# A change to a kernel

A Trainium2 kernel in raw Bass. Each change is traced through the code before it is run; then its result is given, and at the end why.

## The inputs

From the reference program:

~~~python
kernel_name = 'mk_xattn_ffn_d4_seqx_r8_1cff67'
~~~

The reference program's inputs, by name, type and shape:

~~~text
x: float32 [2, 256, 512]
ctx_4096: float32 [2, 512, 512]
mask_BxSxS2_ff0: float32 [2, 256, 512]
mask_SxS2_bk0: bool [256, 512]
L0_xattn_wq: float32 [512, 4096]
L0_xattn_wk: float32 [512, 1024]
L0_xattn_wv: float32 [512, 1024]
L0_xattn_wo: float32 [4096, 512]
L0_ffn_w12: float32 [1024, 512]
L0_ffn_b12: float32 [1024]
L0_ffn_w3: float32 [512, 512]
L0_ffn_b3: float32 [512]
L1_xattn_Wq: float32 [1536, 512]
L1_xattn_Wk: float32 [384, 512]
L1_xattn_Wv: float32 [384, 512]
L1_xattn_Wo: float32 [512, 1536]
L1_ffn_W_base: float32 [512, 512]
L1_ffn_b_base: float32 [512]
L1_ffn_W_router: float32 [8, 512]
L1_ffn_b_router: float32 [8]
L1_ffn_lora_A: float32 [8, 512, 16]
L1_ffn_lora_B: float32 [8, 16, 512]
L2_xattn_Wq: float32 [512, 4096]
L2_xattn_Wk: float32 [512, 512]
L2_xattn_Wv: float32 [512, 512]
L2_xattn_Wo: float32 [4096, 512]
L2_ffn_A: float32 [64, 16, 512]
L2_ffn_B: float32 [64, 512, 16]
L2_ffn_Wr: float32 [64, 512]
L3_xattn_w_q: float32 [512, 512]
L3_xattn_w_k: float32 [128, 512]
L3_xattn_w_v: float32 [128, 512]
L3_xattn_w_out: float32 [512, 512]
L3_ffn_W1: float32 [2048, 512]
L3_ffn_b1: float32 [2048]
L3_ffn_W2: float32 [512, 2048]
L3_ffn_b2: float32 [512]
~~~

## The kernel

This version passes the check below. Parts that the changes do not touch are left out, as marked.

~~~python
from contextlib import ExitStack
import numpy as np
import concourse.bass as bass
from concourse import mybir
ALU = mybir.AluOpType
ACT = mybir.ActivationFunctionType
AX = mybir.AxisListType
F32 = mybir.dt.float32
F32R = mybir.dt.float32r
BF16 = mybir.dt.bfloat16
U8 = mybir.dt.uint8
P = 128
B, SQ, SK, D = 2, 256, 512, 512
T = B * SQ
C = B * SK
DK = D // P
TT = T // P
HG = 4
NEG = -3.0e38
F32_MAX = 3.4028234663852886e38
MAGIC = 12582912.0
FFN_H = 2048
KB = 1024
class Layer:
    def __init__(self, name, groups, hd, self_keys, kv_every, rope):
        self.name, self.groups, self.hd, self.kv_every, self.rope = name, groups, hd, kv_every, rope
        self.self_keys = self_keys
        self.keys = SK + (SQ if self_keys else 0)
        self.kt = self.keys // P
        self.parts = 3 if self_keys else 2
        self.kv_tiles = 3 * self.parts
        self.kv_hi = 2 * self.parts
        self.pieces = [(0, 4), (4, 2)] if self_keys else [(0, 4)]
        self.scale = float(hd) ** -0.5
L0 = Layer("l0", 8, 128, False, 1, True)
L1 = Layer("l1", 4, 96, True, 1, False)
L2 = Layer("l2", 8, 128, True, 2, False)
TILES = 2 * B * HG
# ... lines 39 to 45 stand in the diff
        base = nc.sbuf_base
        base = base() if callable(base) else base
        base = (base + 31) // 32 * 32
        def at(name, shape, dt, kb):
            return nc.alloc_sbuf_tensor_at(name, shape, dt, offset=base + int(kb * KB))
        def sem(name):
            return ctx.enter_context(nc.semaphore(name))
        x = at("x", [P, TT, D], F32, 0)
        xn = at("xn", [P, TT, D], F32, 8)
        xT = [at("xT_hi", [P, DK, T], F32R, 16), at("xT_lo", [P, DK, T], F32R, 24)]
        cT = [at("cT_hi", [P, DK, C], F32R, 32), at("cT_lo", [P, DK, C], F32R, 48)]
        W = {"q": [at("wq_hi", [P, 4, 512], F32R, 64), at("wq_lo", [P, 4, 512], F32R, 72)],
             "o": [at("wo_hi", [P, 4, 512], F32R, 80), at("wo_lo", [P, 4, 512], F32R, 88)],
             "kv": [at("wkv_hi", [P, 4, 256], F32R, 96), at("wkv_lo", [P, 4, 256], F32R, 100)]}
        raw_big = at("raw_big", [P, 4, 512], F32, 104)
        raw_kv = at("raw_kv", [P, 4, 256], F32, 112)
        RAW = {"q": raw_big, "o": raw_big, "kv": raw_kv}
        ident = at("ident", [P, P], F32, 116)
# ... lines 64 to 69 left out
        nmax = at("nmax", [P, TILES], F32, 116.8125)
        rsum = at("rsum", [P, TILES], F32, 116.875)
        rinv = at("rinv", [P, TILES], F32, 116.9375)
        R0 = 117.5
# ... lines 74 to 76 left out
        def attention_space(l):
            s = Space()
            o = R0
            def take(name, shape, dt):
                nonlocal o
                size = int(np.prod(shape[1:])) * 4
                a = at(f"{l.name}_{name}", shape, dt, o)
                o += size / KB
                return a
            s.q = [take("q_hi", [P, HG, T], F32R), take("q_lo", [P, HG, T], F32R)]
            s.k = [take("k_hi", [P, B, l.keys], F32R), take("k_lo", [P, B, l.keys], F32R)]
            s.v = [take("v_hi", [P, B, l.kt, P], F32R), take("v_lo", [P, B, l.kt, P], F32R)]
            s.pt = [[take(f"pt{i}_{n}", [P, l.kt, SQ], F32R) for n in ("hi", "lo")] for i in range(2)]
            s.ot = [take("ot_hi", [P, HG, T], F32R), take("ot_lo", [P, HG, T], F32R)]
            s.p = take("p", [P, 3, l.keys], F32)
            if l.rope:
                s.cos, s.sin = take("cos", [P, SK], F32), take("sin", [P, SK], F32)
                s.ra, s.rb = take("ra", [P, 2, 512], F32), take("rb", [P, 2, 512], F32)
                s.mask = take("mask", [P, TT, SK], F32)
# ... lines 96 to 115 stand in the diff
        f0_e = at("f0_e", [P, 2, 512], F32, R0 + 3)
        f0_s = at("f0_s", [P, 512], F32, R0 + 7)
        f0_g = at("f0_g", [P, 512], F32, R0 + 9)
        f_h = [at("f_h_hi", [P, 4, T], F32R, R0 + 11), at("f_h_lo", [P, 4, T], F32R, R0 + 19)]
        f1_br = at("f1_br", [P, 8], F32, R0 + 2)
        f1_z = at("f1_z", [P, TT, 8], F32, R0 + 3)
        f1_zs = at("f1_zs", [P, TT, 8], F32, R0 + 3.25)
        f1_c = at("f1_c", [P, TT, 8], F32, R0 + 3.5)
        f1_tau = at("f1_tau", [P, TT], F32, R0 + 3.75)
        f1_w = at("f1_w", [P, TT, 8], F32, R0 + 4)
        f1_h = at("f1_h", [P, TT, P], F32, R0 + 5)
        f1_ht = [at("f1_ht_hi", [P, T], F32R, R0 + 7), at("f1_ht_lo", [P, T], F32R, R0 + 9)]
# ... lines 128 to 168 left out
        ps_s = [ctx.enter_context(nc.psum_tensor(f"ps_s{i}", [P, 2, 512], F32)) for i in range(2)]
        ps_t = [ctx.enter_context(nc.psum_tensor(f"ps_t{i}", [P, 512], F32)) for i in range(3)]
        ps_o = ctx.enter_context(nc.psum_tensor("ps_o", [P, 512], F32))
        ring = [ps_s[0][:, 0, :], ps_s[0][:, 1, :], ps_s[1][:, 0, :], ps_s[1][:, 1, :]]
        s_const = sem("const_in")
        s_x = sem("x_in")
        s_ctx = sem("context_in")
        s_lay = sem("layer_consts_in")
        s_ident = sem("ident_made")
        s_csplit = sem("context_split")
        s_chi = sem("context_hi")
        s_ve = sem("var_eps_ready")
        s_rstd = sem("rstd_ready")
        s_xn = sem("xn_ready")
        w_in = {r: sem(f"w_{r}_in") for r in ("q", "kv", "o")}
        w_rdy = {r: sem(f"w_{r}_split") for r in ("q", "kv", "o")}
        g_full = sem("gemm_tile_full")
        g_hi = sem("gemm_tile_hi_out")
        g_free = sem("gemm_tile_out")
        s_link = sem("dve_chain")
        s_plink = sem("pool_chain")
        s_ra = sem("rotated")
        s_S = sem("scores_ready")
        s_max = sem("max_ready")
        s_exp = sem("probs_ready")
        s_rec = sem("sum_inverse_ready")
        s_scl = [sem("even_probs_normalised"), sem("odd_probs_normalised")]
        s_T = sem("probs_turned")
        s_thi = sem("turned_hi_out")
        s_tlo = sem("turned_lo_out")
        s_pv = sem("attention_out_ready")
        s_ohi = sem("attention_out_hi")
        s_olo = sem("attention_out_lo")
        s_go = sem("tile_taken")
        s_rot = sem("rotation_parts")
        s_swap = sem("halves_swapped")
        s_nat = sem("rows_in")
        s_out = sem("stored")
# ... lines 207 to 212 left out
        def phase(name, **adds):
            START[name] = Start(**counts)
            for k, v in adds.items():
                counts[k] += v
        def attention_counts(l):
            n = l.groups
            kv = n // l.kv_every
            phase(l.name, g=kv * l.kv_tiles + n * 8, hi=kv * l.kv_hi + n * HG, tile=n * TILES,
                  piece=n * TILES * len(l.pieces), unit=n * UNITS, q=n, kv=kv, o=n,
                  ra=n * (HG + 2) if l.rope else 0)
        phase("ln0", g=4, hi=4)
        attention_counts(L0)
        phase("ln1", g=4, hi=4)
        phase("f0", g=8 + 4, hi=0, q=2, o=1)
        phase("ln2", g=4, hi=4)
        attention_counts(L1)
        phase("ln3", g=4, hi=4)
        phase("f1", g=4 + 4 + 1 + 4, hi=1, q=1, kv=1, o=1)
        phase("ln4", g=4, hi=4)
        attention_counts(L2)
# ... lines 233 to 239 stand in the diff
            pe.matmul(o, a[0], b[0], start=start, stop=False)
            pe.matmul(o, a[0], b[1], start=False, stop=False)
            return pe.matmul(o, a[1], b[0], start=False, stop=stop)
        def planes(t, *index):
            return [p[index] for p in t]
        def load(sp, role, n, src, before, parts=P, cols=512, tiles=4):
            if before is not None:
                sp.wait_ge(w_rdy[before[0]], before[1] * 8)
            sp.dma_start(RAW[role][0:parts, 0:tiles, 0:cols], src).then_inc(w_in[role], 16)
        def split(pool, role, n, used, piece, parts=P, cols=512):
            if piece == 0:
                pool.wait_ge(w_in[role], n * 16 + 16)
                if used is not None:
                    pool.wait_ge(g_full, used)
            w = RAW[role][0:parts, piece, 0:cols]
            hi = W[role][0][0:parts, piece, 0:cols]
            lo = W[role][1][0:parts, piece, 0:cols]
            pool.tensor_tensor(hi, w, one[0:parts, 0:1].to_broadcast([parts, cols]), ALU.mult).then_inc(w_rdy[role], 1)
            pool.wait_ge(w_rdy[role], n * 8 + (2 * piece + 1))
            pool.tensor_tensor(lo, w, hi.bitcast(F32), ALU.subtract).then_inc(w_rdy[role], 1)
        def split_all(pool, role, n, used, parts=P, cols=512):
            for piece in range(4):
                split(pool, role, n, used, piece, parts, cols)
        class Norm:
            def __init__(self, i):
                self.i, self.c = i, START[f"ln{i}"]
            def dve(self, e, link):
                if self.c.g:
                    e.wait_ge(g_free, self.c.g)
                for t in range(TT):
                    last = e.bn_stats(st[:, t, :], x[:, t, :])
                link(last)
                for t in range(TT):
                    last = e.bn_aggr(mv[:, t, :], st[:, t, :])
                link(last)
                e.tensor_scalar(veps[:, :], mv[:, :, 1], 1e-5, None, ALU.add).then_inc(s_ve, 1)
# ... lines 276 to 278 left out
                for t in range(TT):
                    e.tensor_scalar(xn[:, t, :], x[:, t, :], mv[:, t, 0:1], rstd[:, t:t + 1],
                                    ALU.subtract, ALU.mult).then_inc(s_xn, 1)
# ... lines 282 to 290 left out
        def turn_pe(e, src, g):
            for d in range(4):
                if g + d > 3:
                    e.wait_ge(g_free, g + d - 3)
                for t in range(TT):
                    mm = e.transpose(ring[(g + d) % 4][:, t * P:(t + 1) * P], src[:, t, d * P:(d + 1) * P], ident[:, :])
                mm.then_inc(g_full, 1)
        def hi_act(e, dst, src, g, scale=1.0):
            e.wait_ge(g_full, g + 1)
            e.activation(dst, src, ACT.Copy, scale=scale).then_inc(g_hi, 1)
        def lo_dve(e, dst, hi, src, hin, scale=1.0):
            e.wait_ge(g_hi, hin + 1)
            if scale == 1.0:
                e.tensor_tensor(dst, src, hi.bitcast(F32), ALU.subtract).then_inc(g_free, 1)
                return
            e.scalar_tensor_tensor(out=dst, in0=src, scalar=scale, in1=hi.bitcast(F32),
                                   op0=ALU.mult, op1=ALU.subtract).then_inc(g_free, 1)
        def turn_act(e, g, hi, dst):
            for d in range(4):
                hi_act(e, dst[0][:, d, :], ring[(g + d) % 4], g + d)
        def turn_dve(e, g, hi, dst):
            for d in range(4):
                lo_dve(e, dst[1][:, d, :], dst[0][:, d, :], ring[(g + d) % 4], hi + d)
        class Attention:
# ... lines 315 to 364 left out
            def pe(self, e):
                l, c, sp = self.l, self.c, self.s
                hd = l.hd
                def body(e, it, last):
                    g0 = self.g_start(it, 0) - l.kv_tiles
                    n = 0
                    e.wait_ge(w_rdy["kv"], it * 8 + (8 * c.kv + 8))
# ... lines 372 to 395 left out
                    for s in range(self.per):
# ... lines 397 to 407 left out
                        def scores(i):
                            u, qt = i // 2, i % 2
# ... lines 410 to 452 left out
            def act(self, e):
                l, c, sp = self.l, self.c, self.s
                hd = l.hd
                def body(e, it, last):
                    g0 = self.g_start(it, 0) - l.kv_tiles
                    h0 = self.hi_start(it, 0) - l.kv_hi
# ... lines 459 to 486 left out
                    for s in range(self.per):
# ... lines 488 to 500 left out
                        for i in range(PIPE):
# ... lines 502 to 511 left out
                            if 0 <= i - 2 < TILES:
                                j = i - 2
                                u, qt = j // 2, j % 2
# ... lines 515 to 523 left out
                            if i < TILES:
                                e.wait_ge(s_max, g * TILES + (c.tile + i + 1))
                                src = sp.p[:, i % 3, :] if l.rope else ps_flat(i)[:, 0:l.keys]
                                e.activation(sp.p[:, i % 3, :], src, ACT.Exp, bias=nmax[:, i:i + 1],
                                             scale=-1.0 if l.rope else 1.0,
                                             accum_out=rsum[:, i:i + 1]).then_inc(s_exp, 1)
                self.loop(e, body)
            def dve(self, e, link):
                l, c, sp = self.l, self.c, self.s
                hd = l.hd
                def body(e, it, last):
                    g0 = self.g_start(it, 0) - l.kv_tiles
                    h0 = self.hi_start(it, 0) - l.kv_hi
                    n = 0
                    ra0 = it * (HG + 2) + c.ra if l.rope else None
                    def rotate(n, gn, r, ra):
# ... lines 540 to 550 left out
                        pt = ring[n % 4]
# ... lines 552 to 581 left out
                    for s in range(self.per):
# ... lines 583 to 595 left out
                        for i in range(PIPE):
# ... lines 597 to 609 left out
                            if i < TILES:
                                b, qt = i // (2 * HG), i % 2
                                e.wait_ge(s_S, g * TILES + (c.tile + i + 1))
                                if l.rope:
# ... lines 614 to 616 left out
                                    e.tensor_tensor_reduce(out=sp.p[:, i % 3, :], in0=ps_s[i % 2][:, 0, :],
                                                           in1=sp.mask[:, 2 * b + qt, :], scale=-1.0, scalar=F32_MAX,
                                                           op0=ALU.add, op1=ALU.min,
                                                           accum_out=nmax[:, i:i + 1]).then_inc(s_max, 1)
# ... lines 621 to 623 left out
                            if 0 <= i - 2 < TILES:
                                j = i - 2
                                u, qt = j // 2, j % 2
                                for m, (k0, nk) in enumerate(l.pieces):
                                    p = j * np_ + m
                                    e.wait_ge(s_thi, g * (TILES * np_) + (c.piece + p + 1))
                                    pt = [a[:, k0:k0 + nk, qt * P:(qt + 1) * P] for a in sp.pt[u % 2]]
# ... lines 631 to 650 left out
        def ring_of(n, c):
            return ring[(c.g + n) % 4]
        def take_bank(e, n, c):
            if c.g + n > 3:
                e.wait_ge(g_free, c.g + n - 3)
            return ring_of(n, c)
        def token_gemm(e, n, c, a, b, kts, width=512):
            for t in range(TT):
                o = take_bank(e, n + t, c)
                for k in kts:
                    mm = passes(e, o[:, 0:width], a(k, t), b(k), k == kts[0], k == kts[-1])
                mm.then_inc(g_full, 1)
        def add_to_x(e, n, c):
            for t in range(TT):
                e.wait_ge(g_full, c.g + n + t + 1)
                e.tensor_tensor(x[:, t, :], ring_of(n + t, c), x[:, t, :], ALU.add).then_inc(g_free, 1)
        def add_row(e, row, link):
            for t in range(TT):
                last = e.tensor_tensor(x[:, t, :], x[:, t, :], row, ALU.add)
            link(last)
        def xT_of(d, t):
            return planes(xT, slice(None), d, slice(t * P, (t + 1) * P))
        c0 = START["f0"]
        s_f0e, s_f0s, s_f0hi, s_f0lo = (sem(f"f0_{n}") for n in ("exp", "bias_negated", "hi", "lo"))
# ... lines 675 to 700 left out
        def f0_act(e):
            for j in range(4):
# ... lines 703 to 706 left out
                e.activation(f0_e[:, j % 2, :], ring_of(2 * j, c0), ACT.Exp, bias=f0_nb[:, j:j + 1],
                             scale=-1.0).then_inc(s_f0e, 1)
                e.wait_ge(g_free, c0.g + 2 * j + 2)
                e.activation(f_h[0][:, j, :], f0_g[:, :], ACT.Copy).then_inc(s_f0hi, 1)
        def f0_dve(e, link):
            e.wait_ge(s_lay, LAY["f0"])
            e.tensor_scalar(f0_nb[:, :], f0_b12[:, :], -1.0, None, ALU.mult).then_inc(s_f0s, 1)
            for j in range(4):
# ... lines 715 to 717 left out
                e.scalar_tensor_tensor(out=f0_s[:, :], in0=ring_of(2 * j, c0), scalar=f0_b12[:, j:j + 1],
                                       in1=f0_e[:, j % 2, :], op0=ALU.add, op1=ALU.mult).then_inc(g_free, 1)
                e.wait_ge(g_full, c0.g + 2 * j + 2)
                e.wait_ge(g_free, c0.g + 2 * j + 1)
                e.scalar_tensor_tensor(out=f0_g[:, :], in0=ring_of(2 * j + 1, c0), scalar=f0_b12[:, 4 + j:5 + j],
                                       in1=f0_s[:, :], op0=ALU.add, op1=ALU.mult).then_inc(g_free, 1)
                e.wait_ge(s_f0hi, j + 1)
                e.tensor_tensor(f_h[1][:, j, :], f0_g[:, :], f_h[0][:, j, :].bitcast(F32),
                                ALU.subtract).then_inc(s_f0lo, 1)
# ... lines 727 to 729 left out
        def f1_sp(e):
# ... lines 731 to 733 left out
            e.dma_start(f_rowb[:, :], A["f1_bb"]).then_inc(s_lay, 16)
            e.dma_start(f1_br[:, :], A["f1_br"]).then_inc(s_lay, 16)
# ... lines 736 to 741 left out
        s_f1h = sem("f1_experts_weighted")
        def f1_pe(e):
            e.wait_ge(w_rdy["kv"], 8 * (c1.kv + 1))
            token_gemm(e, 0, c1, xT_of, lambda k: planes(W["kv"], slice(None), k, slice(0, 136)), range(DK), 136)
            e.wait_ge(w_rdy["q"], 8 * (c1.q + 1))
# ... lines 747 to 753 left out
            e.wait_ge(w_rdy["o"], 8 * (c1.o + 1))
# ... lines 755 to 761 left out
        def f1_dve(e, link):
            e.wait_ge(s_lay, LAY["f1"])
            for t in range(TT):
                e.wait_ge(g_full, c1.g + t + 1)
                e.tensor_tensor(f1_z[:, t, :], ring_of(t, c1)[:, 128:136], f1_br[:, :], ALU.add)
                e.tensor_copy(f1_h[:, t, :], ring_of(t, c1)[:, 0:128]).then_inc(g_free, 1)
            e.wait_ge(g_free, c1.g + 4)
            for t in range(TT):
                last = e.max(f1_zs[:, t, :], f1_z[:, t, :])
# ... lines 771 to 774 left out
            for k in range(8):
                last = e.tensor_scalar(f1_zs[:, :, k:k + 1], f1_c[:, :, k:k + 1], -1.0, 1.0 / (k + 1), ALU.add, ALU.mult)
# ... lines 777 to 780 left out
            for t in range(TT):
                hv = f1_h[:, t, :].rearrange("p (e r) -> p e r", e=8)
                e.tensor_tensor(hv, hv, f1_w[:, t, :].unsqueeze(2).to_broadcast([P, 8, 16]), ALU.mult).then_inc(s_f1h, 1)
# ... lines 784 to 788 left out
        s_f2m, s_f2e = sem("f2_max"), sem("f2_exp")
# ... lines 790 to 801 left out
        def f2_pe(e):
            e.wait_ge(w_rdy["kv"], 8 * (c2.kv + 1))
# ... lines 804 to 809 left out
            for half, role in enumerate(("q", "o")):
                e.wait_ge(w_rdy[role], 8 * ((c2.q, c2.o)[half] + 1))
                token_gemm(e, 1 + 4 * half, c2, xT_of, lambda k: planes(W[role], slice(None), k, slice(None)), range(DK))
            for half in range(2):
                e.wait_ge(g_free, c2.g + 5 + 4 * half)
                turn_pe(e, f2_tok[:, half, :, :], c2.g + 9 + 4 * half)
            e.wait_ge(w_rdy["q"], 8 * (c2.q + 2))
            e.wait_ge(w_rdy["o"], 8 * (c2.o + 2))
# ... lines 818 to 820 left out
        def f2_act(e):
            for t in range(TT):
                e.wait_ge(s_f2m, 1)
                e.activation(f2_g[:, t, :], f2_s[:, t, :], ACT.Exp, bias=f2_nm[:, t:t + 1]).then_inc(s_f2e, 1)
            for half in range(2):
                turn_act(e, c2.g + 9 + 4 * half, c2.hi + 4 * half, f2_h[half])
        def f2_dve(e, link):
            e.wait_ge(g_full, c2.g + 1)
            e.tensor_copy(f2_s[:, :, :].rearrange("p t k -> p (t k)"), ring_of(0, c2)[:, 0:256]).then_inc(g_free, 1)
            e.wait_ge(g_free, c2.g + 1)
            for src, k, dst in ((f2_s, 0, f2_a), (f2_a, 1, f2_b)):
                for t in range(TT):
                    last = e.max(f2_m[:, t, k, :], src[:, t, :])
                link(last)
                for t in range(TT):
                    last = e.match_replace(dst[:, t, :], f2_m[:, t, k, :], src[:, t, :], -F32_MAX)
                link(last)
            e.tensor_scalar(f2_nm[:, :], f2_m[:, :, 0, 0], -1.0, None, ALU.mult).then_inc(s_f2m, 1)
            link(e.tensor_tensor(f2_a[:, :, :], f2_b[:, :, :], f2_s[:, :, :], ALU.not_equal))
            e.wait_ge(s_f2e, TT)
            link(e.tensor_tensor(f2_g[:, :, :], f2_g[:, :, :], f2_a[:, :, :], ALU.mult))
            link(e.tensor_reduce(f2_sum[:, :], f2_g[:, :, :], AX.X, ALU.add))
            link(e.reciprocal(f2_r[:, :], f2_sum[:, :]))
            for t in range(TT):
                last = e.tensor_scalar(f2_g[:, t, :], f2_g[:, t, :], f2_r[:, t:t + 1], 2.0, ALU.mult, ALU.mult)
            link(last)
            for half in range(2):
                for t in range(TT):
                    n = 1 + 4 * half + t
                    e.wait_ge(g_full, c2.g + n + 1)
                    e.tensor_tensor(f2_tok[:, half, t, :].rearrange("p (k r) -> p k r", r=16),
                                    ring_of(n, c2).rearrange("p (k r) -> p k r", r=16),
                                    f2_g[:, t, 32 * half:32 * half + 32].unsqueeze(2).to_broadcast([P, 32, 16]),
                                    ALU.mult).then_inc(g_free, 1)
            for half in range(2):
# ... lines 856 to 862 stand in the diff
            e.wait_ge(g_full, c3.g - 4)
# ... lines 864 to 1020 stand in the diff
        def f3_sp(e):
            e.wait_ge(g_full, cf.g - 4)
            e.dma_start(q_b1[:, :], A["f3_b1"]).then_inc(s_lay, 16)
            for cc in range(8):
                if cc:
                    e.wait_ge(s4["C"], cc)
                e.dma_start(q_nat[:, :], A["f3_w1n"][cc] if cc < 4 else A["f3_w2n"][cc - 4]).then_inc(s_nat, 16)
            for cc in range(8):
                role = "qo"[cc % 2]
                src = A["f3_w1"][cc] if cc < 4 else A["f3_w2"][cc - 4]
                before = ("o", cf.o + cc // 2) if role == "q" else ("q", cf.q + cc // 2 + 1)
                load(e, role, (cf.q if role == "q" else cf.o) + cc // 2, src, before)
# ... lines 1033 to 1047 left out
        def f3_pe(e):
            for cc in range(8):
                e.wait_ge(s4["C"], cc + 1)
# ... lines 1051 to 1077 left out
            e.wait_ge(s4["qx"], DK)
            e.wait_ge(s4["xo"], 1)
            for j in range(HT):
# ... lines 1081 to 1086 left out
                e.wait_ge(w_rdy[role], 8 * ((cf.q, cf.o)[cc % 2] + cc // 2 + 1))
# ... lines 1088 to 1095 left out
            for hb in range(HT):
                cc, role = 4 + hb // 4, "qo"[(hb // 4) % 2]
                e.wait_ge(w_rdy[role], 8 * ((cf.q, cf.o)[cc % 2] + cc // 2 + 1))
                e.wait_ge(s4["lo"], hb + 1)
# ... lines 1100 to 1106 left out
            mm.then_inc(s4["acc"], 1)
        def f3_act(e):
            for cc in range(8):
                e.wait_ge(s4["B"], cc + 1)
                if cc:
                    e.wait_ge(s4["turned"], 2 * cc)
                e.activation(q_int[:, :], q_nat[:, :], ACT.Copy, bias=-MAGIC).then_inc(s4["C"], 1)
                for part in range(2):
# ... lines 1115 to 1117 left out
                    dst = q_w1[:, 2 * part:2 * part + 2, cc * 512:(cc + 1) * 512] if cc < 4 else \
                        q_w2[:, 8 * part:8 * part + 8, (cc - 4) * P:(cc - 3) * P]
                    e.activation(dst, src, ACT.Copy).then_inc(s4["out"], 1)
            e.wait_ge(s_lay, LAY["f3"])
            for j in range(HT):
                e.wait_ge(g_free, cf.g + 3 + 2 * j + 2)
                e.activation(h[:, j, :], h[:, j, :], ACT.Identity, bias=q_b1[:, j:j + 1]).then_inc(s4["bias"], 1)
            e.wait_ge(s4["row"], 2)
            for hb in range(HT):
                if hb >= 4:
                    e.wait_ge(s4["used"], hb - 3)
                e.activation(ho[0][:, hb % 4, :], h[:, hb, :], ACT.Copy, scale=q_mo[:, hb:hb + 1]).then_inc(s4["hi"], 1)
        def f3_dve(e, link):
            e.memset(ones[:, :], 1.0)
            link(e.tensor_copy(identb[:, :], ident[:, :]))
            for cc in range(8):
# ... lines 1134 to 1142 left out
                for a in range(w):
                    v = q_nat[:, a * (2048 // w):(a + 1) * (2048 // w)]
                    last = e.tensor_scalar(v, v, q_cm[:, a:a + 1], MAGIC, ALU.mult, ALU.add)
                link(last)
                e.tensor_scalar(q_nat[:, :], q_nat[:, :], MAGIC + 127.0, MAGIC - 127.0, ALU.min, ALU.max).then_inc(s4["B"], 1)
            def largest(v, tiles):
                e.memset(q_amn[:, :], 0.0)
                link(e.memset(q_amx[:, :], 0.0))
                for j in range(tiles):
                    for row, op in ((q_amx, ALU.max), (q_amn, ALU.min)):
                        last = e.scalar_tensor_tensor(out=row[:, :], in0=v[:, j, :], scalar=q_mi[:, j:j + 1],
                                                      in1=row[:, :], op0=ALU.mult, op1=op)
                    link(last)
                e.scalar_tensor_tensor(out=q_amx[:, :], in0=q_amn[:, :], scalar=-1.0, in1=q_amx[:, :],
                                       op0=ALU.mult, op1=ALU.max).then_inc(s4["row"], 1)
            def make_diag(scales, which):
                for t in range(4):
                    last = e.tensor_scalar(diag4[:, t, :], ident[:, :], scales[:, t:t + 1], None, ALU.mult)
                last.then_inc(s4["diag"], 1)
            def token_scales(g, which):
                e.wait_ge(g_full, cf.g + g + 1)
                e.tensor_reduce(q_tm[:, :], ring_of(g, cf).rearrange("p (t n) -> p t n", t=TT), AX.X, ALU.max).then_inc(g_free, 1)
# ... lines 1165 to 1168 left out
                e.tensor_copy(q_srow[:, :], ring_of(g + 1, cf)).then_inc(g_free, 1)
# ... lines 1170 to 1186 left out
            for d in range(DK):
                for y in range(2):
                    last = e.tensor_scalar(xT[y][:, d, :], xT[y][:, d, :].bitcast(F32), q_mo[:, d:d + 1], None, ALU.mult)
# ... lines 1190 to 1203 left out
            for j in range(0, HT, 4):
                e.wait_ge(s4["bias"], j + 4)
                last = e.tensor_reduce(q_cm[:, j:j + 4], h[:, j:j + 4, :], AX.X, ALU.max, apply_absolute_value=True)
# ... lines 1207 to 1233 left out
        def _(e):
# ... lines 1235 to 1255 left out
        def _(e):
# ... lines 1257 to 1283 left out
        def _(e):
# ... lines 1285 to 1305 left out
            e.wait_ge(g_free, START["l3"].g)
# ... lines 1307 to 1310 left out
        def _(e):
            e.wait_ge(s_ctx, 16)
            for d in range(DK):
                e.activation(cT[0][:, d, :], craw[:, d, :], ACT.Copy).then_inc(s_chi, 1)
# ... lines 1315 to 1331 left out
        def _(e):
            links = [0]
            def link(ins):
                links[0] += 1
                ins.then_inc(s_link, 1)
                e.wait_ge(s_link, links[0])
# ... lines 1338 to 1359 left out
def _layout(i):
    import numpy as np
    def k_tiles(w):
        return w.reshape(-1, 128, w.shape[1]).transpose(1, 0, 2)
# ... lines 1364 to 1384 left out
    a["l2_wkv"] = np.concatenate([groups(i["L2_xattn_Wk"], 4), groups(i["L2_xattn_Wv"], 4)], -1)
    a["l2_wo"] = head_rows(i["L2_xattn_Wo"], 8, 128)
    a["f0_w12"] = groups(i["L0_ffn_w12"].T, 2)
    a["f0_w3"] = k_tiles(i["L0_ffn_w3"].T)
    a["f0_b12"] = i["L0_ffn_b12"].reshape(8, 128).T
    a["f0_b3"] = rows(i["L0_ffn_b3"])
    a["f1_wb"] = k_tiles(i["L1_ffn_W_base"].T)
    a["f1_bb"] = rows(i["L1_ffn_b_base"])
    a["f1_br"] = rows(i["L1_ffn_b_router"])
    a["f1_wa"] = k_tiles(np.concatenate([i["L1_ffn_lora_A"].transpose(1, 0, 2).reshape(512, 128), i["L1_ffn_W_router"].T], 1))
    a["f1_lb"] = i["L1_ffn_lora_B"].reshape(128, 4, 128)
    a["f2_wr"] = k_tiles(i["L2_ffn_Wr"].T)
    a["f2_wa"] = groups(i["L2_ffn_A"].reshape(1024, 512).T, 2)
    a["f2_wb"] = i["L2_ffn_B"].transpose(0, 2, 1).reshape(2, 4, 128, 512).transpose(0, 2, 1, 3)
    wq = i["L3_xattn_w_q"].reshape(2, 4, 4, 16, 512).transpose(0, 2, 1, 3, 4)
    wq = np.stack([wq, wq], 3).reshape(1024, 512)
    wk = i["L3_xattn_w_k"].reshape(2, 4, 16, 512)
# ... lines 1402 to 1408 stand in the diff
    a["f3_w1"] = groups(i["L3_ffn_W1"].T, 4)
    a["f3_w1n"] = i["L3_ffn_W1"].reshape(4, 4, 128, 512).transpose(0, 2, 1, 3).reshape(4, 128, 2048)
    a["f3_w2"] = i["L3_ffn_W2"].T.reshape(4, 4, 128, 512).transpose(0, 2, 1, 3)
    a["f3_w2n"] = i["L3_ffn_W2"].reshape(4, 128, 2048)
    a["f3_b1"] = i["L3_ffn_b1"].reshape(16, 128).T
    a["f3_b2"] = rows(i["L3_ffn_b2"])
    return {k: np.ascontiguousarray(v) for k, v in a.items()}
def kernel(**inputs):
    import numpy as _np
    import concourse.bacc as _bacc
    from concourse import mybir as _mybir
    from concourse.bass_utils import run_bass_kernel_spmd as _run
# ... lines 1421 to 1423 left out
    A = {k[3:]: nc.dram_tensor(k, v.shape, _mybir.dt.from_np(v.dtype), kind="ExternalInput").ap() for k, v in arrays.items()}
# ... lines 1425 to 1428 left out
~~~

## The check

Each version is built for the chip and then run in the instruction-level simulator with its race detector on. The run must end, and the outputs must be finite and agree with the reference within bounds. A version can fail by a data race, a semaphore race, a deadlock, NaN or inf, wrong values, a read of memory that it has not written, or a refusal by the build. The simulator fills memory that was never written with NaN and refuses most reads of bytes that still belong to an earlier tile.

## Change 1, to the kernel above

~~~diff
--- before.py
+++ after.py
@@ -39,7 +39,8 @@
 UNITS = B * HG
 PIPE = TILES + 4
 L3_TILES = 4 * 16
-L3_PIPE = L3_TILES + 4
+L3_UNITS = L3_TILES // 2
+L3_PIPE = L3_TILES + 5
 def program(nc, A, out):
     ctx = ExitStack()
     with ctx:
@@ -96,20 +97,18 @@
             return s
         SP = {l.name: attention_space(l) for l in (L0, L1, L2)}
         l3x = at("l3_x", [P, 4, T], F32R, R0)
-        l3y = [at("l3_y_hi", [P, C], F32R, R0 + 8), at("l3_y_lo", [P, C], F32R, R0 + 12)]
-        l3v = at("l3_v", [P, C // P, 4, 2, 16], F32R, R0 + 16)
-        l3pt = [[at(f"l3_pt{i}_{n}", [P, 4, P], F32R, R0 + 20 + 4 * i + 2 * j) for j, n in enumerate(("hi", "lo"))]
+        l3v = at("l3_v", [P, C // P, 4, 2, 16], F32R, R0 + 8)
+        l3pt = [[at(f"l3_pt{i}_{n}", [P, 4, SQ], F32R, R0 + 12 + 8 * i + 4 * j) for j, n in enumerate(("hi", "lo"))]
                 for i in range(2)]
-        l3p = at("l3_p", [P, 3, SK], F32, R0 + 28)
-        l3m8 = at("l3_m8", [P, 2, SK], U8, R0 + 34)
-        l3mask = at("l3_mask", [P, 2, SK], F32, R0 + 35)
-        l3t = at("l3_t", [P, 2, 512], F32R, R0 + 39)
-        l3k = at("l3_k", [P, 2, 512], F32, R0 + 43)
-        l3sel = at("l3_sel", [P, 2], F32, R0 + 47)
-        l3half = at("l3_half", [P, 256], F32, R0 + 48)
-        l3rs = at("l3_rs", [P, 64], F32, R0 + 49)
-        l3nm = at("l3_nm", [P, 64], F32, R0 + 49.25)
-        l3ri = at("l3_ri", [P, 16], F32, R0 + 49.5)
+        l3p = at("l3_p", [P, 4, SK], F32, R0 + 28)
+        l3mask = at("l3_mask", [P, 2, SK], F32, R0 + 36)
+        l3m8 = at("l3_m8", [P, 2, SK], U8, R0 + 40)
+        l3sel = at("l3_sel", [P, 2], F32, R0 + 41)
+        l3ot = [at(f"l3_ot_{n}", [P, 4, T], F32R, R0 + 42 + 8 * j) for j, n in enumerate(("hi", "lo"))]
+        l3y = [[at(f"l3_y{g}_{n}", [P, C], F32R, R0 + 58 + 8 * g + 4 * j) for j, n in enumerate(("hi", "lo"))]
+               for g in range(4)]
+        l3t = at("l3_t", [P, 2, 512], F32R, 8)
+        l3k = at("l3_k", [P, 2, 512], F32, 12)
         f_rowb = at("f_rowb", [P, 512], F32, R0)
         f0_b12 = at("f0_b12", [P, 8], F32, R0 + 2)
         f0_nb = at("f0_nb", [P, 8], F32, R0 + 2.25)
@@ -233,7 +232,7 @@
         phase("ln5", g=4, hi=4)
         phase("f2", g=1 + 8 + 8 + 4, hi=8, q=2, kv=1, o=2)
         phase("ln6", g=4, hi=4)
-        phase("l3", g=2 * (4 + 2 + 2) + 4 + 4, hi=2 * (4 + 2 + 2) + 4, tile=128, piece=128, unit=8, q=2, kv=2, o=1)
+        phase("l3", g=2 * (2 + 2 + 2 + 4 + 4), hi=2 * (2 + 2 + 4), q=2, kv=2, o=2)
         phase("ln7", g=4, hi=4)
         phase("f3", q=4, o=4)
         def passes(pe, o, a, b, start, stop):
@@ -856,7 +855,8 @@
                 turn_dve(e, c2.g + 9 + 4 * half, c2.hi + 4 * half, f2_h[half])
             add_to_x(e, 17, c2)
         c3 = START["l3"]
-        s3 = {n: sem(f"l3_{n}") for n in ("S", "max", "exp", "T", "thi", "tlo", "pv", "oout", "mask", "hi", "k")}
+        s3 = {n: sem(f"l3_{n}") for n in ("S", "max", "exp", "rec", "scl", "T", "thi", "tlo", "pv", "ohi", "olo", "zero")}
+        L3_G = 14
         def l3_sp(e):
             load(e, "kv", c3.kv, A["l3_wkv"][0], ("kv", c3.kv), cols=192)
             load(e, "q", c3.q, A["l3_wq"][0], ("o", c3.o))
@@ -864,157 +864,195 @@
             e.dma_start(l3m8[:, :, :], A["l3_mask"]).then_inc(s_lay, 16)
             e.dma_start(l3sel[:, :], A["l3_sel"]).then_inc(s_lay, 16)
             load(e, "kv", c3.kv + 1, A["l3_wkv"][1], ("kv", c3.kv + 1), cols=192)
-            load(e, "q", c3.q + 1, A["l3_wq"][1], ("q", c3.q + 1))
-            load(e, "o", c3.o, A["l3_wo"], ("q", c3.q + 2))
+            load(e, "o", c3.o, A["l3_wo"][0], ("q", c3.q + 1))
+            load(e, "q", c3.q + 1, A["l3_wq"][1], ("o", c3.o + 1))
+            load(e, "o", c3.o + 1, A["l3_wo"][1], ("q", c3.q + 2))
         def l3_pool_first(e):
             split_all(e, "kv", c3.kv, c3.g - 8, cols=192)
             split_all(e, "q", c3.q, c3.g - 4)
         def l3_pool(e):
-            split_all(e, "kv", c3.kv + 1, c3.g + 8, cols=192)
-            split_all(e, "q", c3.q + 1, c3.g + 8)
+            for g in range(4):
+                for y in range(2):
+                    e.memset(l3y[g][y][:, :].bitcast(F32), 0.0).then_inc(s3["zero"], 1)
             split_all(e, "o", c3.o, c3.g - 4)
+            split_all(e, "kv", c3.kv + 1, c3.g + 4, cols=192)
+            for G in range(2):
+                if G == 1:
+                    split_all(e, "o", c3.o + 1, c3.g + L3_G)
+                for i in range(L3_TILES):
+                    e.wait_ge(s3["rec"], G * L3_TILES + i + 1)
+                    e.tensor_tensor(l3p[:, i % 4, :], l3p[:, i % 4, :], rinv[:, i % TILES:i % TILES + 1].to_broadcast([P, SK]),
+                                    ALU.mult).then_inc(s3["scl"], 1)
+                    if G == 0 and i % 16 == 8:
+                        split(e, "q", c3.q + 1, c3.g + 10, i // 16)
         def l3_tile(i):
-            bq, idx = i // 16, i % 16
-            return bq // 2, bq % 2, idx // 4, idx % 4
+            return i // 16, i // 4 % 4, i // 2 % 2, i % 2
+        def l3_out(u):
+            return ps_s[0][:, 1, 0:SQ] if u % 2 else ps_o[:, 0:SQ]
         def l3_pe(e):
             for G in range(2):
-                n = 8 * G
+                n = L3_G * G
                 e.wait_ge(w_rdy["kv"], 8 * (c3.kv + G + 1))
+                for lo, hi in ((0, P), (P, 192)):
+                    for b in range(B):
+                        o = take_bank(e, n, c3)
+                        for d in range(DK):
+                            mm = passes(e, o[0:hi - lo, :], planes(W["kv"], slice(None), d, slice(lo, hi)),
+                                        planes(cT, slice(None), d, slice(b * SK, (b + 1) * SK)), d == 0, d == DK - 1)
+                        mm.then_inc(g_full, 1)
+                        n += 1
                 for b in range(B):
-                    o = take_bank(e, n + b, c3)
-                    for d in range(DK):
-                        mm = passes(e, o, planes(W["kv"], slice(None), d, slice(0, P)),
-                                    planes(cT, slice(None), d, slice(b * SK, (b + 1) * SK)), d == 0, d == DK - 1)
+                    o = take_bank(e, n, c3)
+                    e.wait_ge(g_free, c3.g + n - 1)
+                    for t in range(4):
+                        mm = e.transpose(o[:, t * 64:(t + 1) * 64], l3k[0:64, b, t * P:(t + 1) * P], ident[0:64, 0:64])
                     mm.then_inc(g_full, 1)
-                for b in range(B):
-                    o = take_bank(e, n + 2 + b, c3)
-                    for t in range(4):
-                        for d in range(DK):
-                            mm = passes(e, o[:, t * 64:(t + 1) * 64],
-                                        planes(cT, slice(None), d, slice(b * SK + t * P, b * SK + (t + 1) * P)),
-                                        planes(W["kv"], slice(None), d, slice(P, 192)), d == 0, d == DK - 1)
-                    mm.then_inc(g_full, 1)
+                    n += 1
                 e.wait_ge(w_rdy["q"], 8 * (c3.q + G + 1))
                 for m in range(4):
-                    o = take_bank(e, n + 4 + m, c3)
+                    o = take_bank(e, n, c3)
                     for d in range(DK):
                         mm = passes(e, o, planes(W["q"], slice(None), d, slice(m * P, (m + 1) * P)),
                                     planes(xT, slice(None), d, slice(None)), d == 0, d == DK - 1)
                     mm.then_inc(g_full, 1)
-                e.wait_ge(g_free, c3.g + n + 8)
-                k0 = G * L3_TILES
+                    n += 1
+                e.wait_ge(g_free, c3.g + n)
+                k0, u0 = G * L3_TILES, G * L3_UNITS
                 for i in range(L3_PIPE):
                     if i < L3_TILES:
-                        b, qt, m, g = l3_tile(i)
+                        m, g, b, qt = l3_tile(i)
                         if i >= 2:
                             e.wait_ge(s3["max"], k0 + i - 1)
                         for y in range(2):
-                            mm = e.matmul(ps_s[i % 2][:, 0, :],
-                                          l3x[32 * g:32 * g + 32, m, b * SQ + qt * P:b * SQ + (qt + 1) * P],
-                                          l3y[y][32 * g:32 * g + 32, b * SK:(b + 1) * SK], start=y == 0, stop=y == 1)
+                            mm = e.matmul(ps_s[i % 2][:, 0, :], l3x[:, m, b * SQ + qt * P:b * SQ + (qt + 1) * P],
+                                          l3y[g][y][:, b * SK:(b + 1) * SK], start=y == 0, stop=y == 1)
                         mm.then_inc(s3["S"], 1)
-                    j = i - 2
+                    j = i - 3
                     if 0 <= j < L3_TILES:
-                        e.wait_ge(s3["exp"], k0 + j + 1)
+                        e.wait_ge(s3["scl"], k0 + j + 1)
                         if k0 + j >= 3:
                             e.wait_ge(s3["tlo"], k0 + j - 2)
                         for k in range(4):
-                            mm = e.transpose(ps_t[j % 3][:, k * P:(k + 1) * P], l3p[:, j % 3, k * P:(k + 1) * P], ident[:, :])
+                            mm = e.transpose(ps_t[j % 3][:, k * P:(k + 1) * P], l3p[:, j % 4, k * P:(k + 1) * P], ident[:, :])
                         mm.then_inc(s3["T"], 1)
-                    j = i - 4
-                    if 0 <= j < L3_TILES:
-                        b, qt, m, g = l3_tile(j)
-                        e.wait_ge(s3["tlo"], k0 + j + 1)
-                        if j % 16 == 0 and k0 + j:
-                            e.wait_ge(s3["oout"], (k0 + j) // 16)
-                        o = ps_o[:, (j % 16) * 32:(j % 16) * 32 + 32]
+                    if i >= 5 and i % 2 == 1:
+                        u = (i - 5) // 2
+                        b = u % B
+                        e.wait_ge(s3["tlo"], k0 + 2 * u + 2)
+                        if u >= 2:
+                            e.wait_ge(s3["olo"], u0 + u - 1)
                         for k in range(4):
                             for y in range(2):
-                                mm = e.matmul(o, l3pt[j % 2][y][:, k, :],
-                                              l3v[:, b * 4 + k, g, :, :].rearrange("p a d -> p (a d)"),
-                                              start=k == 0 and y == 0, stop=k == 3 and y == 1)
+                                mm = e.matmul(l3_out(u), l3v[:, b * 4 + k, :, :, :].rearrange("p g a d -> p (g a d)"),
+                                              l3pt[u % 2][y][:, k, :], start=k == 0 and y == 0, stop=k == 3 and y == 1)
                         mm.then_inc(s3["pv"], 1)
-            e.wait_ge(s3["oout"], 8)
-            turn_pe(e, xn, c3.g + 16)
-            e.wait_ge(w_rdy["o"], 8 * (c3.o + 1))
-            e.wait_ge(g_free, c3.g + 20)
-            token_gemm(e, 20, c3, xT_of, lambda k: planes(W["o"], slice(None), k, slice(None)), range(4))
+                e.wait_ge(s3["olo"], u0 + L3_UNITS)
+                e.wait_ge(w_rdy["o"], 8 * (c3.o + G + 1))
+                token_gemm(e, n, c3, lambda k, t: planes(l3ot, slice(None), k, slice(t * P, (t + 1) * P)),
+                           lambda k: planes(W["o"], slice(None), k, slice(None)), range(4))
+        def l3_ot(u, y):
+            m, g, b, _ = l3_tile(2 * u)
+            return l3ot[y][32 * g:32 * g + 32, m, b * SQ:(b + 1) * SQ]
         def l3_act(e):
-            hc = c3.hi
+            e.wait_ge(s3["zero"], 8)
             for G in range(2):
-                n = c3.g + 8 * G
+                n = c3.g + L3_G * G
                 for b in range(B):
-                    hi_act(e, l3y[0][:, b * SK:(b + 1) * SK], ring[(n + b) % 4], n + b)
+                    e.wait_ge(g_full, n + b + 1)
+                    for g in range(4):
+                        last = e.activation(l3y[g][0][32 * g:32 * g + 32, b * SK:(b + 1) * SK],
+                                            ring[(n + b) % 4][32 * g:32 * g + 32, :], ACT.Copy)
+                    last.then_inc(g_hi, 1)
+                n += 4
                 for b in range(B):
                     hi_act(e, l3v[:, b * 4:b * 4 + 4, :, 0, :],
-                           ring[(n + 2 + b) % 4][:, 0:256].rearrange("p (t g d) -> p t g d", t=4, d=16), n + 2 + b)
+                           ring[(n + b) % 4][:, 0:256].rearrange("p (t g d) -> p t g d", t=4, d=16), n + b)
+                n += 2
                 for m in range(4):
                     if m >= 2:
-                        e.wait_ge(g_free, n + 4 + m - 1)
-                    hi_act(e, l3t[:, m % 2, :], ring[(n + 4 + m) % 4], n + 4 + m, 0.25)
-                k0 = G * L3_TILES
-                for i in range(L3_PIPE):
+                        e.wait_ge(g_free, n + m - 1)
+                    hi_act(e, l3t[:, m % 2, :], ring[(n + m) % 4], n + m, 0.25)
+                k0, u0 = G * L3_TILES, G * L3_UNITS
+                for i in range(L3_PIPE + 1):
+                    if i >= 6 and i % 2 == 0:
+                        u = (i - 6) // 2
+                        g = u // B % 4
+                        e.wait_ge(s3["pv"], u0 + u + 1)
+                        e.activation(l3_ot(u, 0), l3_out(u)[32 * g:32 * g + 32, :], ACT.Copy).then_inc(s3["ohi"], 1)
                     j = i - 3
                     if 0 <= j < L3_TILES:
+                        u = j // 2
                         e.wait_ge(s3["T"], k0 + j + 1)
-                        if k0 + j >= 2:
-                            e.wait_ge(s3["pv"], k0 + j - 1)
-                        e.activation(l3pt[j % 2][0][:, :, :].rearrange("p k q -> p (k q)"), ps_t[j % 3][:, :],
-                                     ACT.Copy).then_inc(s3["thi"], 1)
+                        if u >= 2:
+                            e.wait_ge(s3["pv"], u0 + u - 1)
+                        e.activation(l3pt[u % 2][0][:, :, j % 2 * P:(j % 2 + 1) * P],
+                                     ps_t[j % 3][:, :].rearrange("p (k q) -> p k q", q=P), ACT.Copy).then_inc(s3["thi"], 1)
                     if i < L3_TILES:
+                        c = i % TILES
                         e.wait_ge(s3["max"], k0 + i + 1)
-                        e.activation(l3p[:, i % 3, :], l3p[:, i % 3, :], ACT.Exp, bias=l3nm[:, i:i + 1], scale=-1.0,
-                                     accum_out=l3rs[:, i:i + 1]).then_inc(s3["exp"], 1)
-            turn_act(e, c3.g + 16, hc + 16, xT)
+                        e.activation(l3p[:, i % 4, :], l3p[:, i % 4, :], ACT.Exp, bias=nmax[:, c:c + 1], scale=-1.0,
+                                     accum_out=rsum[:, c:c + 1]).then_inc(s3["exp"], 1)
         def l3_dve(e, link):
             e.wait_ge(s_lay, LAY["l3"])
             link(e.tensor_scalar(l3mask[:, :, :], l3m8[:, :, :], -1.0, -NEG, ALU.add, ALU.mult))
+            e.wait_ge(s3["zero"], 8)
             for G in range(2):
-                n = 8 * G
+                n = L3_G * G
                 h0 = c3.hi + 8 * G
                 for b in range(B):
-                    lo_dve(e, l3y[1][:, b * SK:(b + 1) * SK], l3y[0][:, b * SK:(b + 1) * SK], ring_of(n + b, c3), h0 + b)
+                    e.wait_ge(g_hi, h0 + b + 1)
+                    for g in range(4):
+                        y = [a[32 * g:32 * g + 32, b * SK:(b + 1) * SK] for a in l3y[g]]
+                        last = e.tensor_tensor(y[1], ring_of(n + b, c3)[32 * g:32 * g + 32, :], y[0].bitcast(F32), ALU.subtract)
+                    last.then_inc(g_free, 1)
+                n += 2
+                for b in range(B):
+                    e.wait_ge(g_full, c3.g + n + b + 1)
+                    e.tensor_copy(l3k[0:64, b, :], ring_of(n + b, c3)[0:64, :]).then_inc(g_free, 1)
+                n += 2
                 for b in range(B):
                     e.wait_ge(g_hi, h0 + 2 + b + 1)
                     e.tensor_tensor(l3v[:, b * 4:b * 4 + 4, :, 1, :],
-                                    ring_of(n + 2 + b, c3)[:, 0:256].rearrange("p (t g d) -> p t g d", t=4, d=16),
+                                    ring_of(n + b, c3)[:, 0:256].rearrange("p (t g d) -> p t g d", t=4, d=16),
                                     l3v[:, b * 4:b * 4 + 4, :, 0, :].bitcast(F32), ALU.subtract).then_inc(g_free, 1)
+                n += 2
                 for m in range(4):
                     e.wait_ge(g_hi, h0 + 4 + m + 1)
-                    link(e.tensor_scalar(l3k[:, m % 2, :], ring_of(n + 4 + m, c3), l3sel[:, 0:1], None, ALU.mult))
+                    link(e.tensor_scalar(l3k[:, m % 2, :], ring_of(n + m, c3), l3sel[:, 0:1], None, ALU.mult))
                     e.scalar_tensor_tensor(out=l3x[:, m, :], in0=l3t[:, m % 2, :].bitcast(F32), scalar=l3sel[:, 1:2],
                                            in1=l3k[:, m % 2, :], op0=ALU.mult, op1=ALU.add).then_inc(g_free, 1)
-                k0 = G * L3_TILES
+                n += 4
+                k0, u0 = G * L3_TILES, G * L3_UNITS
                 for i in range(L3_PIPE + 1):
+                    j = i - 1
+                    if 0 <= j < L3_TILES:
+                        c = j % TILES
+                        e.wait_ge(s3["exp"], k0 + j + 1)
+                        if k0 + j >= TILES:
+                            e.wait_ge(s3["scl"], k0 + j + 1 - TILES)
+                        e.reciprocal(rinv[:, c:c + 1], rsum[:, c:c + 1]).then_inc(s3["rec"], 1)
+                    if i >= 6 and i % 2 == 0:
+                        u = (i - 6) // 2
+                        g = u // B % 4
+                        e.wait_ge(s3["ohi"], u0 + u + 1)
+                        e.tensor_tensor(l3_ot(u, 1), l3_out(u)[32 * g:32 * g + 32, :], l3_ot(u, 0).bitcast(F32),
+                                        ALU.subtract).then_inc(s3["olo"], 1)
                     if i < L3_TILES:
-                        b, qt, m, g = l3_tile(i)
+                        m, g, b, qt = l3_tile(i)
+                        c = i % TILES
                         e.wait_ge(s3["S"], k0 + i + 1)
-                        if k0 + i >= 3:
-                            e.wait_ge(s3["T"], k0 + i - 2)
-                        e.tensor_tensor_reduce(out=l3p[:, i % 3, :], in0=ps_s[i % 2][:, 0, :], in1=l3mask[:, qt, :],
+                        if k0 + i >= 4:
+                            e.wait_ge(s3["T"], k0 + i - 3)
+                        e.tensor_tensor_reduce(out=l3p[:, i % 4, :], in0=ps_s[i % 2][:, 0, :], in1=l3mask[:, qt, :],
                                                scale=-1.0, scalar=F32_MAX, op0=ALU.add, op1=ALU.min,
-                                               accum_out=l3nm[:, i:i + 1]).then_inc(s3["max"], 1)
+                                               accum_out=nmax[:, c:c + 1]).then_inc(s3["max"], 1)
                     j = i - 3
                     if 0 <= j < L3_TILES:
+                        pt = [a[:, :, j % 2 * P:(j % 2 + 1) * P] for a in l3pt[j // 2 % 2]]
                         e.wait_ge(s3["thi"], k0 + j + 1)
-                        e.tensor_tensor(l3pt[j % 2][1][:, :, :].rearrange("p k q -> p (k q)"), ps_t[j % 3][:, :],
-                                        l3pt[j % 2][0][:, :, :].rearrange("p k q -> p (k q)").bitcast(F32),
+                        e.tensor_tensor(pt[1], ps_t[j % 3][:, :].rearrange("p (k q) -> p k q", q=P), pt[0].bitcast(F32),
                                         ALU.subtract).then_inc(s3["tlo"], 1)
-                    j = i - 5
-                    if 0 <= j < L3_TILES and j % 16 == 15:
-                        bq = j // 16
-                        e.wait_ge(s3["pv"], k0 + j + 1)
-                        acc = ps_o[:, :].rearrange("p (h a d) -> p h a d", a=2, d=16)
-                        dst = xn[:, bq, G * 256:(G + 1) * 256].rearrange("p (h d) -> p h d", d=16)
-                        half = l3half[:, :].rearrange("p (h d) -> p h d", d=16)
-                        e.reciprocal(l3ri[:, :], l3rs[:, bq * 16:bq * 16 + 16])
-                        link(e.tensor_copy(half, acc[:, :, 1, :]))
-                        e.tensor_tensor(half, acc[:, :, 0, :], half, ALU.add).then_inc(s3["k"], 1)
-                        e.wait_ge(s3["k"], G * 4 + bq + 1)
-                        e.tensor_tensor(dst, half, l3ri[:, :].unsqueeze(2).to_broadcast([P, 16, 16]), ALU.mult)\
-                            .then_inc(s3["oout"], 1)
-            turn_dve(e, c3.g + 16, c3.hi + 16, xT)
-            add_to_x(e, 20, c3)
+                add_to_x(e, n, c3)
         cf = START["f3"]
         s4 = {n: sem(f"f3_{n}") for n in ("A", "B", "C", "turned", "out", "b1", "qx", "xo", "row", "diag",
                                          "srow", "bias", "hi", "lo", "used", "acc", "hq", "fin", "pw")}
@@ -1402,7 +1440,8 @@
     wk = np.stack([wk, wk], 2).reshape(256, 512)
     a["l3_wq"] = groups(wq.T, 2)
     a["l3_wkv"] = np.concatenate([groups(wk.T, 2), groups(i["L3_xattn_w_v"].T, 2)], -1)
-    a["l3_wo"] = k_tiles(i["L3_xattn_w_out"].T.reshape(2, 4, 4, 16, 512).transpose(0, 2, 1, 3, 4).reshape(512, 512))
+    wo = i["L3_xattn_w_out"].T.reshape(2, 4, 4, 16, 512).transpose(0, 2, 1, 3, 4)
+    a["l3_wo"] = np.stack([wo, wo], 3).reshape(2, 4, 128, 512).transpose(0, 2, 1, 3)
     a["l3_mask"] = i["mask_SxS2_bk0"].reshape(2, 128, 512).transpose(1, 0, 2)
     lo = (np.arange(128) % 32 >= 16).astype(np.float32)
     a["l3_sel"] = np.stack([lo * np.float32(0.25), 1 - 2 * lo], 1).astype(np.float32)
~~~

### Trace

1. Hunks in order.
- Constants: `L3_UNITS` = 32, `L3_PIPE` = 69.
- Buffers: `l3y` becomes four hi/lo pairs, `l3pt` doubles, `l3p` has 4 slots, `l3ot` is new, `l3t`/`l3k` move to 8 and 12 KiB over `xn`. `l3half`, `l3rs`, `l3nm` and `l3ri` go.
- `phase("l3")`: g=28, hi=16, o=2.
- Semaphores: `rec`, `scl`, `ohi`, `olo`, `zero` added; `oout`, `mask`, `hi`, `k` dropped.
- SP/Pool: two `o` loads, eight memsets, probability normalisation, interleaved `q` splits.
- PE/ACT/DVE: V through a transpose, scores over 128 partitions, PV into `ps_o` or `ps_s[0][:,1]`, output gemm per G.
- Layout: `l3_wo` with each 16 rows doubled.

2. Space. `l3v` is 8·4·2·16·4 = 4096 B, R0+8..12. `l3pt` has four pieces of 4 KiB, R0+12..28; `l3p` 8 KiB to 36; mask to 40; m8 to 41; sel at 41; `l3ot` 42..58; `l3y` 58..90. Is R0+90 too high? L0's attention space is 16+8+8+16+16+6+4+8+8 = 90 KiB, so the end is R0+90 = 207.5 KiB, or 212,480 B above base, exactly what the passing kernel already takes. No buffers overlap.

3. Tile counts. PE per G: tiles 0,1 (K), 2,3 (V), 4,5 (transposes), 6..9 (Q), 10..13 (output) = 14 = `L3_G`, total 28. ACT `g_hi`: 2+2+4 = 8 per G, matching `h0 = c3.hi + 8 * G`. DVE `g_free`: y 2, copy 2, v 2, m 4, add 4 = 14, in the same order as the banks. All constants agree.

4. `l3k` over `xn`. Does DVE overwrite `xn` before PE has turned it? The copy waits `g_full, c3.g + n + b + 1` = c3.g+3, past ln6's transposes; the Trainium skill's TensorE page says matmuls complete in program order. ACT writes `l3t` only after tile 6. PE reads `l3k[0:64, b]` after `e.wait_ge(g_free, c3.g + n - 1)`: n=4 gives c3.g+3 (copy 0), n=5 gives c3.g+4 (copy 1). The later `l3k[:, m % 2, :]` write waits `g_hi` of tile 6, after both transposes. In G=1, n=18 gives c3.g+17, correct again. Only partitions 0..63 are transposed, and those are written.

5. Zeroing. `l3y[g][y]` is read on all 128 partitions. Who writes the other 96? Eight memsets, each incrementing `zero`; ACT and DVE both wait for 8 before their quadrant writes, and PE follows through `g_free`. Could a memset hit live f2 data? `l3_pool_first` has already waited `c3.g - 4`, f2's last gemm. The quadrants read and written both start at 32g, legal and matched. For G=1 the rewrite waits `g_full` of tile 14, after all G=0 scores. The zeros outside the group stay, so each score is the 32-row product it was before.

6. Score pipeline slots. i=0,1: the banks are free by `g_free, c3.g + n`, n=10. i=2 waits max ≥ 1. `l3p` slot i%4: i=4 waits T ≥ 1, tile 0 turned; G=1 i=0 waits T ≥ 61, tile 60, slot 0. `ps_t[j%3]`: j=3 waits tlo ≥ 1. At G=1 j=0, tile 63 used bank 63%3 = 0, yet only tlo ≥ 62 is asked. Race? PE earlier waited `olo` ≥ 32, whose PV needed tlo ≥ 64. Closed by that wait.

7. Sixteen-column statistics. `nmax[:, c]` at i=16 overwrites tile 0's: T ≥ 13 implies exp 0 done. `rsum` at i=16: ACT waits max ≥ 17, and DVE issued the reciprocal of tile 0 long before; FIFO. `rinv` at j=16 waits scl ≥ 1, so Pool has read tile 0's. At G=1 j=0 it waits scl ≥ 49, tile 48, column 0. The counts hold.

8. PV banks. u=0 goes to `ps_o`, u=1 to `ps_s[0][:,1]`, neither a score bank. u=2 waits olo ≥ 1, so unit 0 is read out. ACT reads first, DVE waits `ohi`; no two engines share the bank. `l3pt[u%2]`: at u=2 ACT waits pv ≥ 1; DVE follows through thi. At G=1, u=0 needs nothing beyond the full `olo` wait. After the loop `token_gemm` takes ring banks: olo 32 comes after every DVE score read, in order.

9. Deadlock? At PE i=7: scores 7 need max 6; T of tile 4 needs scl 5, from rec in DVE trip 5; PV u=1 needs tlo 4, from DVE trip 6, which needs ohi 1 from ACT trip 6, which needs pv 1 from PE trip 5. Each goes backward. Last: PE i=67 does u=31; ACT and DVE run to i=69 and reach u=31 at i=68. PE's final T is at i=66.

10. Weights. raw_big order is q, o, q, o: `("q", c3.q+1)`, `("o", c3.o+1)`, `("q", c3.q+2)`. Pool splits `o`, then kv after c3.g+4, then q pieces at i=8,24,40,56 with used c3.g+10. Could G=1's `o` split hang? It needs g_full c3.g+14, which PE reaches from the first `o` split and olo 32, neither needing later Pool work. `W["kv"]` is last read by tile 3, so +4 is right; f3's first `q` load waits `o` count cf.o = c3.o+2, consistent.

11. Values. For tile i, l3_tile gives m=i//16, g=i//4%4, b=i//2%2, qt=i%2; `l3_tile(2 * u)` gives b=u%2, g=u//2%4, as used. PV output partition is 32g+16a+d; taking g's quadrant holds hi-V and lo-V parts, and the doubled `wo` rows sum them. The order (G, m, g, 16) matches `wq`. Probabilities are normalised before PV, replacing the removed `l3ri` multiply. V from the transpose has columns g·16+d, matching "(t g d)".

12. Operands. Pool touches only SBUF. V gemm writes `o[0:64, :]`, 512 columns, one bank. The memsets use an F32 view of tiles read as F32R; the Trainium skill does not say how a builder treats that, and no printed line shows a refusal. Pool calls' order and f3's Pool splits are in omitted lines.

13. Weighing. No fault was found. The riskiest access is the reuse of `ps_t[0]` and PV banks across G, closed by `e.wait_ge(s3["olo"], u0 + L3_UNITS)`; next is `l3k` over `xn`, closed by the `g_full` wait. The forecast is a pass, with residual doubt about the F32 memset and unseen lines.

Verdict before the run: it passes the check (chance of passing: 85 in 100).

### Result

The version passed the check.

## Why change 1 passed

A near version was refused by the build:

~~~text
AssertionError: memset: ap has dtype dt.float32r, which MEMSET cannot write (the compiler back end fails NEFF generation with NCC_IXCG864, an ISA check); memset a float32 bitcast of the access pattern instead, ap.bitcast(dt.float32), which fills it with the constant's float32 bits (a float32r matmul truncates the low 12 mantissa bits of whatever the tile holds)
  line 1465, in kernel: program(nc, A, out)
  line 1293, in program: @block.gpsimd
  line 1318, in _: l3_pool(e)
  line 876, in l3_pool: e.memset(l3y[g][y][:, :], 0.0).then_inc(s3["zero"], 1)
~~~

From that version to this one:

~~~diff
--- before.py
+++ after.py
@@ -874,5 +874,5 @@
             for g in range(4):
                 for y in range(2):
-                    e.memset(l3y[g][y][:, :], 0.0).then_inc(s3["zero"], 1)
+                    e.memset(l3y[g][y][:, :].bitcast(F32), 0.0).then_inc(s3["zero"], 1)
             split_all(e, "o", c3.o, c3.g - 4)
             split_all(e, "kv", c3.kv + 1, c3.g + 4, cols=192)
~~~

The new `l3y` tiles are read by the score matmuls on all 128 partitions, but ACT and DVE fill only one 32-partition quadrant of each. The other 96 must be zero, so Pool clears all eight tiles, and ACT and DVE both hold at `e.wait_ge(s3["zero"], 8)`.

These tiles are declared `F32R` because they feed matmuls. The line that keeps the clearing legal is `e.memset(l3y[g][y][:, :].bitcast(F32), 0.0)`. The near version differs only in lacking `.bitcast(F32)`, and the build stopped there: "ap has dtype dt.float32r, which MEMSET cannot write". The message gives the deciding rule, and its remedy is the float32 bitcast used here. The constant is 0.0, whose bits are all zero, so the float32r truncation of the low 12 mantissa bits that the message mentions loses nothing.

The remaining order is kept by code. `e.wait_ge(s3["olo"], u0 + L3_UNITS)` separates the two values of G for the `ps_t` and PV banks. `e.wait_ge(g_full, c3.g + n + b + 1)` keeps `l3k` off `xn` until ln6's transposes are done.

On a chip. No chip run of this version is shown, and a pass in the simulator leaves that open.

The trace in hindsight. The forecast was right. Step 5 decided the values: it showed who writes the 96 partitions that no group fills. Steps 6 to 9 closed the slot, bank and order risks.

Step 12 reached the exact line where the near version broke, but left it open: "the Trainium skill does not say how a builder treats that". The message settles it: float32r memset is refused, the float32 bitcast is accepted. Step 13 ranked the PSUM reuse across G as riskiest; the near version's run concerns the memset dtype instead. Step 7 rests `rsum` on "FIFO"; the printed waits also order it, since max 17 needs T 13, which needs scl 13, which needs rec 13. The order of Pool's calls rested on omitted lines.

To carry over. When a change zero-fills tiles declared float32r for matmuls, check that the memset writes through a float32 bitcast, and that every engine writing part of such a tile waits for the fill.
